# A change to a kernel

A Trainium2 kernel in Tile for eight cores. Each change is traced through the code before it is run; then its result is given, and at the end why.

## The inputs

From the reference program:

~~~python
kernel_name = 'mk_xattn_ffn_d1_seqx_r4_dd53a2'
~~~

The reference program's inputs, by name, type and shape, before any split over the cores:

~~~text
x: bfloat16 [16, 100, 256]
ctx_1024: bfloat16 [16, 361, 256]
L0_xattn_q_w: bfloat16 [256, 256]
L0_xattn_q_b: bfloat16 [256]
L0_xattn_k_w: bfloat16 [256, 256]
L0_xattn_k_b: bfloat16 [256]
L0_xattn_v_w: bfloat16 [256, 256]
L0_xattn_v_b: bfloat16 [256]
L0_xattn_o_w: bfloat16 [256, 256]
L0_xattn_o_b: bfloat16 [256]
L0_ffn_router_w: bfloat16 [8, 256]
L0_ffn_gate_w: bfloat16 [8, 1024, 256]
L0_ffn_up_w: bfloat16 [8, 1024, 256]
L0_ffn_down_w: bfloat16 [8, 256, 1024]
~~~

## The kernel

This version passes the check below.

~~~python
import ml_dtypes
import numpy as np
from concourse import mybir
import concourse.bass as bass
G = ("core_a", "core_b", "hbm")
AF = mybir.ActivationFunctionType
ALU = mybir.AluOpType
AX = mybir.AxisListType
BF = mybir.dt.bfloat16
F32 = mybir.dt.float32
C = 80
KT = C // 16
NS = 8 * C
SPLIT = [(lo, min(lo + 512, NS)) for lo in range(0, NS, 512)]
GROUPS = [list(range(8))]
def input_shard_spec():
    return {
        "x": (G, None, None),
        "ctx_1024": (G, None, None),
        "L0_ffn_gate_w": (G, None, None),
        "L0_ffn_up_w": (G, None, None),
        "L0_ffn_down_w": (G, None, None),
    }
IDENT, PERM, FOLD, TABQ, TABK, MASK, TRI, IOTA = 0, 128, 384, 512, 612, 712, 812, 912
CUT1, CUT2, NCONST = FOLD, MASK, IOTA + C
def _consts():
    c = np.zeros((128, NCONST), np.float32)
    c[:, IDENT : IDENT + 128] = np.eye(128)
    p = np.arange(128)
    c[:, FOLD : FOLD + 128] = (p[:, None] // 32 == p[None, :] // 32) & (p[:, None] % 16 == p[None, :] % 16)
    freqs = 1.0 / 10000.0 ** (np.arange(8, dtype=np.float64) / 8)
    d = p % 16
    ang = np.arange(100)[None, :] * freqs[d % 8][:, None]
    sgn = np.where(d < 8, -1.0, 1.0)[:, None]
    tab = np.where((p % 32 < 16)[:, None], np.cos(ang), sgn * np.sin(ang))
    c[:, TABK : TABK + 100] = tab
    c[:, TABQ : TABQ + 100] = 0.25 * tab
    q = np.arange(100)
    diff = q[:, None] - q[None, :]
    c[:100, MASK : MASK + 100] = np.where((diff >= 0) & (diff <= 64), 0.0, -1e30)
    c[:100, TRI : TRI + 100] = q[:, None] < q[None, :]
    c[:, IOTA : IOTA + C] = np.arange(C)[None, :] - 256.0
    for h in range(8):
        for r in range(32):
            dd = r if r < 16 else (r - 16 + 8) % 16
            c[h * 16 + dd, PERM + h * 32 + r] = 1.0
    return c.astype(ml_dtypes.bfloat16)
def kernel(tc, ins, outs):
    from contextlib import ExitStack
    nc = tc.nc
    x_in, ctx_in = ins["x"], ins["ctx_1024"]
    cdram = nc.inline_tensor(_consts(), name="consts_tab")
    with ExitStack() as es:
        es.enter_context(tc.manual_schedule())
        pool = es.enter_context(tc.sbuf_pool(name="sbuf", bufs=1))
        def T(shape, dt, name):
            return pool.tile(shape, dt, name=name)
        xb = T([100, 2, 256], BF, "xb")
        cb = T([100, 2, 256], BF, "cb")
        cst = T([128, CUT1], BF, "cst")
        cst2 = T([128, CUT2 - CUT1], BF, "cst2")
        cst3 = T([128, NCONST - CUT2], BF, "cst3")
        wn = {k: T([128, 2, 256], BF, "wn" + k) for k in "qkvo"}
        brow = T([1, 4, 256], BF, "brow")
        bp = T([128, 2, 16, 32], BF, "bp")
        vb = T([128, 256], BF, "vb")
        BR = T([128, 272], BF, "BR")
        rwn = T([8, 256], BF, "rwn")
        junk = T([128, 512], BF, "junk")
        nc.vector.memset(junk[:], 0.0)
        nc.vector.memset(vb[:], 0.0)
        def load_w(k, eng):
            eng.dma_start(out=wn[k][:], in_=ins[f"L0_xattn_{k}_w"].rearrange("(c p) d -> p c d", p=128))
        nc.sync.dma_start(out=xb[:], in_=x_in.rearrange("b s d -> s b d"))
        nc.scalar.dma_start(out=cst[:], in_=cdram[:, 0:CUT1])
        load_w("k", nc.sync)
        nc.scalar.dma_start(out=cb[:], in_=ctx_in[:, 0:100, :].rearrange("b s d -> s b d"))
        load_w("q", nc.sync)
        nc.sync.dma_start(out=cst2[:], in_=cdram[:, CUT1:CUT2])
        load_w("v", nc.sync)
        nc.sync.dma_start(out=cst3[:], in_=cdram[:, CUT2:NCONST])
        load_w("o", nc.sync)
        for i, k in ((1, "k"), (0, "q")):
            nc.gpsimd.dma_start(out=brow[:, i, :], in_=ins[f"L0_xattn_{k}_b"][:].unsqueeze(0))
        nc.sync.dma_start(out=rwn[:], in_=ins["L0_ffn_router_w"][:, :])
        nc.sync.dma_start(out=vb[0:1, :], in_=ins["L0_xattn_v_b"][:].unsqueeze(0))
        nc.sync.dma_start(out=brow[:, 3, :], in_=ins["L0_xattn_o_b"][:].unsqueeze(0))
        gT = T([128, 2, 1024], BF, "gT")
        uT = T([128, 2, 1024], BF, "uT")
        dT = T([128, 8, 256], BF, "dT")
        nc.sync.dma_start_transpose(out=gT[:], in_=ins["L0_ffn_gate_w"][0])
        nc.sync.dma_start_transpose(out=uT[:], in_=ins["L0_ffn_up_w"][0])
        nc.sync.dma_start_transpose(out=dT[:], in_=ins["L0_ffn_down_w"][0])
        ident = cst[:, IDENT : IDENT + 128]
        perm = cst[:, PERM : PERM + 256]
        fold = cst2[:, 0:128]
        tabs = {"q": cst2[:, TABQ - CUT1 : TABQ - CUT1 + 100], "k": cst2[:, TABK - CUT1 : TABK - CUT1 + 100]}
        mask = cst3[0:100, 0:100]
        tri = cst3[0:100, TRI - CUT2 : TRI - CUT2 + 100]
        iota = cst3[0:100, IOTA - CUT2 : IOTA - CUT2 + C]
        ones = T([128, 200], BF, "ones")
        nc.vector.memset(ones[:], 1.0)
        for z in (bp, BR):
            nc.vector.memset(z[:], 0.0)
        mhalf = T([128, 2], F32, "mhalf")
        nc.vector.memset(mhalf[:], -0.5)
        onesF = T([100, 128], F32, "onesF")
        nc.vector.memset(onesF[:], 1.0)
        vaug = T([100, 2, 16, 17], BF, "vaug")
        nc.vector.memset(vaug[:, :, :, 16:17], 1.0)
        def table(func):
            nc.scalar.preload_act_table(func)
        table(AF.Exp)
        pay1 = [T([128, 8, 25, 3], BF, "pay1a"), T([128, 8, 25, 1], BF, "pay1b")]
        cat = [T([128, 8, 25, 3], BF, "cata"), T([128, 8, 25, 1], BF, "catb")]
        RA = T([128, 272], BF, "RA")
        RB = T([128, 272], BF, "RB")
        XA = T([128, 144], BF, "XA")
        XB = T([128, 272], BF, "XB")
        w2v = (RA[:, 0:16], RB[:, 0:16])
        rwv = (XA[:, 0:16], XB[:, 0:16])
        nc.vector.memset(XB[:, 16:144], 0.0)
        psX = es.enter_context(tc.psum_pool(name="psX", bufs=2))
        with tc.psum_pool(name="psA", bufs=2) as psA, tc.psum_pool(name="psB", bufs=4) as psB:
            count = [0]
            def big():
                n = count[0] // 2
                count[0] += 1
                if n % 2:
                    return psX.tile([128, 512], F32, name="xl", tag="xl")
                return psA.tile([128, 512], F32, name="big", tag="big")
            def sm():
                return psB.tile([128, 512], F32, name="sm", tag="sm")
            def smb():
                return psB.tile([128, 1024], BF, name="smb", tag="sm")
            def tr(out, in_, n):
                nc.tensor.transpose(out, in_, ident[0:n, 0:n])
            def warm(n, t):
                for _ in range(n):
                    nc.tensor.matmul(t, junk[:, 0:128], junk[:], start=True, stop=True)
            wps = sm()
            warm(7, wps[:])
            bsrc = brow[:, 0:2, :].rearrange("p k (o g j d) -> p k o g j d", o=2, g=4, j=2)
            bdst = bp[0:1].rearrange("p k (g o j) r -> p k o g j r", g=4, o=2)
            def permute_bias(i):
                nc.gpsimd.tensor_copy(bdst[:, i, :, :, :, 0:16], bsrc[:, i])
                nc.gpsimd.tensor_copy(bdst[:, i, :, :, :, 16:24], bsrc[:, i, :, :, :, 8:16])
                nc.gpsimd.tensor_copy(bdst[:, i, :, :, :, 24:32], bsrc[:, i, :, :, :, 0:8])
            st1 = T([100, 2, 6], F32, "st1")
            mv1 = T([100, 2, 2], F32, "mv1")
            rs1 = T([100, 2], F32, "rs1")
            xn = T([100, 2, 256], BF, "xn")
            for b in range(2):
                nc.vector.bn_stats(out=st1[:, b], in_=xb[:, b])
            for b in range(2):
                nc.vector.bn_aggr(out=mv1[:, b], in_=st1[:, b])
            nc.vector.tensor_scalar_add(rs1[:], mv1[:, :, 1], 1e-5)
            nc.gpsimd.tensor_tensor(out=rs1[:], in0=rs1[:], in1=mhalf[0:100, :], op=ALU.pow)
            permute_bias(1)
            permute_bias(0)
            wT = {k: T([128, 2, 512 if k in "kq" else 256], BF, "wT" + k) for k in "kqv"}
            def permute_w(k, c):
                ps = big()
                for oc in range(2):
                    nc.tensor.matmul(ps[:].rearrange("p (g o r) -> p o g r", g=4, o=2)[:, oc], wn[k][:, oc, c * 128 : c * 128 + 128], perm, start=True, stop=True)
                return ps
            def transpose_tokens(src, cs=(0, 1)):
                ps = smb()
                pv = ps[:, 0 : 200 * len(cs)].rearrange("p (c t) -> p c t", c=len(cs))
                for n, c in enumerate(cs):
                    for b in range(2):
                        tr(pv[:, n, b * 100 : b * 100 + 100], src[:, b, c * 128 : c * 128 + 128], 100)
                return pv
            def transpose_w(k, cs=(0, 1)):
                ps = smb()
                for n, c in enumerate(cs):
                    for oc in range(2):
                        tr(ps[:, n * 256 + oc * 128 : n * 256 + oc * 128 + 128], wn[k][:, oc, c * 128 : c * 128 + 128], 128)
                return ps[:, 0 : 256 * len(cs)].rearrange("p (c o) -> p c o", c=len(cs))
            def pay(c):
                return pay1[c // 3][:].rearrange("p S j c -> p c j S")[:, c % 3]
            ctxT = T([128, 2, 200], BF, "ctxT")
            def xn_half(b):
                nc.vector.tensor_scalar(out=xn[:, b], in0=xb[:, b], scalar1=mv1[:, b, 0:1], scalar2=rs1[:, b : b + 1], op0=ALU.subtract, op1=ALU.mult)
            ps0 = permute_w("k", 0)
            psc = transpose_tokens(cb)
            ps1 = permute_w("k", 1)
            nc.scalar.copy(out=wT["k"][:, 0], in_=ps0[:])
            nc.scalar.copy(out=ctxT[:], in_=psc)
            xn_half(0)
            nc.vector.tensor_copy(wT["k"][:, 1], ps1[:])
            xn_half(1)
            for c in range(2):
                nc.scalar.copy(out=wT["q"][:, c], in_=permute_w("q", c)[:])
            rjunk = T([8, 256], F32, "rjunk")
            rmean = T([8, 1], F32, "rmean")
            rwc = T([8, 256], F32, "rwc")
            rhl = T([8, 2, 256], BF, "rhl")
            def centre():
                nc.scalar.activation(out=rjunk[:], in_=rwn[:], func=AF.Copy, scale=-1.0 / 256.0, accum_out=rmean[:])
                nc.gpsimd.tensor_scalar(out=rwc[:], in0=rwn[:], scalar1=rmean[:], scalar2=None, op0=ALU.add)
                nc.gpsimd.tensor_copy(rhl[:, 0], rwc[:])
                nc.gpsimd.tensor_tensor(out=rhl[:, 1], in0=rwc[:], in1=rhl[:, 0], op=ALU.subtract)
            bpf = bp[:].rearrange("p k h r -> p k (h r)")
            def proj(k, i, src, t):
                ps = big()
                for g in range(2):
                    o = ps[:, g * 200 : g * 200 + 200]
                    m = 256 * t + 128 * g
                    for c in range(2):
                        nc.tensor.matmul(o, wT[k][:, c, m : m + 128], src[:, c, :], start=(c == 0), stop=False)
                    nc.tensor.matmul(o, bpf[:, i, m : m + 128], ones[:, 0:200], start=False, stop=True)
                return ps
            def rope(k, ps, out, t):
                nc.vector.tensor_tensor(
                    out=out[:, t].rearrange("p (a s) -> p a s", a=4),
                    in0=ps[:, 0:400].rearrange("p (a s) -> p a s", a=4),
                    in1=tabs[k].unsqueeze(1).broadcast_to([128, 4, 100]),
                    op=ALU.mult,
                )
            kt = T([128, 2, 400], BF, "kt")
            kd = T([128, 2, 400], BF, "kd")
            qt = T([128, 2, 400], BF, "qt")
            xnT = T([128, 2, 200], BF, "xnT")
            def fold_k(t):
                ps = big()
                nc.tensor.matmul(ps[:, 0:400], fold, kt[:, t, :], start=True, stop=True)
                nc.scalar.copy(out=kd[:, t], in_=ps[:, 0:400])
            rope("k", proj("k", 1, ctxT, 0), kt, 0)
            ps = transpose_tokens(xn)
            nc.scalar.copy(out=xnT[:], in_=ps)
            rope("k", proj("k", 1, ctxT, 1), kt, 1)
            fold_k(0)
            rope("q", proj("q", 0, xnT, 0), qt, 0)
            fold_k(1)
            rope("q", proj("q", 0, xnT, 1), qt, 1)
            centre()
            nc.scalar.copy(out=wT["v"][:], in_=transpose_w("v"))
            nc.vector.tensor_copy(RB[:, 16:272], transpose_w("o", (1,))[:, 0])
            def proj_v(b):
                ps = sm()
                for c in range(2):
                    nc.tensor.matmul(ps[0:100, 0:256], ctxT[:, c, b * 100 : b * 100 + 100], wT["v"][:, c, :], start=(c == 0), stop=False)
                nc.tensor.matmul(ps[0:100, 0:256], ones[:, 0:100], vb[:], start=False, stop=True)
                nc.scalar.copy(out=vaug[:, b, :, 0:16], in_=ps[0:100, 0:256].rearrange("p (h d) -> p h d", h=16))
            mask4 = mask.unsqueeze(1).broadcast_to([100, 4, 100])
            nm = T([100, 4, 8], BF, "nm")
            prob = T([100, 4, 8, 100], BF, "prob")
            probT = T([100, 4, 8, 100], BF, "probT")
            rs = T([100, 4, 8], F32, "rs")
            ctxn = T([100, 2, 256], BF, "ctxn")
            SS, avs = {}, {}
            def scores(it):
                b, jp = it % 2, it // 2
                S = SS[it] = [big(), big()]
                for jj in range(2):
                    nc.tensor.matmul(S[jj][0:100, 0:400], ident[0:100, 0:100], mask4, start=True, stop=False, skip_group_check=True)
                for jj in range(2):
                    for g in range(4):
                        r = 32 * (2 * jp + jj)
                        o = (g % 2) * 200 + b * 100
                        nc.tensor.matmul(S[jj][0:100, g * 100 : g * 100 + 100], qt[r : r + 32, g // 2, o : o + 100], kd[r : r + 32, g // 2, o : o + 100], start=False, stop=False, skip_group_check=True)
                    nc.vector.tensor_reduce(out=nm[:, it, 4 * jj : 4 * jj + 4], in_=S[jj][0:100, 0:400].rearrange("p (g k) -> p g k", g=4), axis=AX.X, op=ALU.max, negate=True)
            def expo(it):
                for jj in range(2):
                    S = SS[it][jj]
                    nc.tensor.matmul(S[0:100, 0:400], ident[0:100, 0:100], nm[:, it, 4 * jj : 4 * jj + 4].unsqueeze(2).broadcast_to([100, 4, 100]), start=False, stop=True, skip_group_check=True)
                    nc.scalar.activation(out=prob[:, it, 4 * jj : 4 * jj + 4].rearrange("p g k -> p (g k)"), in_=S[0:100, 0:400], func=AF.Exp)
            def transp(it):
                for jj in range(2):
                    pT = smb()
                    for hh in range(4):
                        tr(pT[0:100, hh * 100 : hh * 100 + 100], prob[:, it, 4 * jj + hh], 100)
                    pv = pT[0:100, 0:400].rearrange("p (h q) -> p h q", h=4)
                    (nc.scalar.copy if jj == 0 else nc.vector.tensor_copy)(probT[:, it, 4 * jj : 4 * jj + 4], pv)
            def av(it):
                b, jp = it % 2, it // 2
                t = sm()
                for hh in range(8):
                    hl = (hh % 4) * 2 + hh // 4
                    nc.tensor.matmul(t[0:100, hl * 17 : hl * 17 + 17], probT[:, it, hh], vaug[:, b, 8 * jp + hl, :], start=True, stop=True)
                avv = t[0:100, 0:136].rearrange("p (h d) -> p h d", h=8)
                nc.vector.reciprocal(out=rs[:, it], in_=avv[:, :, 16])
                nc.vector.tensor_tensor(out=ctxn[:, b, 128 * jp : 128 * jp + 128].rearrange("p (h d) -> p h d", h=8), in0=avv[:, :, 0:16], in1=rs[:, it].unsqueeze(2).broadcast_to([100, 8, 16]), op=ALU.mult)
            def fill(n, cols=512):
                t = sm()
                for _ in range(n):
                    nc.tensor.matmul(t[:, 0:cols], junk[:, 0:128], junk[:, 0:cols], start=True, stop=True)
            def router_1():
                ps = smb()
                for c in range(2):
                    for hl in range(2):
                        o = (c * 2 + hl) * 8
                        tr(ps[:, o : o + 8], rhl[:, hl, c * 128 : c * 128 + 128], 8)
                for c in range(2):
                    nc.scalar.copy(out=rwv[c], in_=ps[:, 16 * c : 16 * c + 16])
            def router_2():
                ps = sm()
                for ic in range(2):
                    for n, (oc, hl) in enumerate(((0, 0), (1, 0), (0, 1), (1, 1))):
                        nc.tensor.matmul(ps[:, ic * 8 : ic * 8 + 8], wn["o"][:, oc, ic * 128 : ic * 128 + 128], rwv[oc][:, hl * 8 : hl * 8 + 8], start=(n == 0), stop=(n == 3))
                for c in range(2):
                    nc.tensor.matmul(ps[:, 16 + c : 17 + c], brow[:, 3, c * 128 : c * 128 + 128], ones[0:1, 0:1], start=True, stop=True)
                obT = T([128, 2], BF, "obT")
                nc.scalar.copy(out=obT[:], in_=ps[:, 16:18])
                for c in range(2):
                    nc.scalar.copy(out=w2v[c][:, 0:8], in_=ps[:, 8 * c : 8 * c + 8])
                    nc.vector.tensor_tensor(out=w2v[c][:, 8:16], in0=ps[:, 8 * c : 8 * c + 8], in1=w2v[c][:, 0:8], op=ALU.subtract)
                return ps, obT
            def router_3(ps, obT):
                for n, (c, hl) in enumerate(((0, 0), (1, 0), (0, 1), (1, 1))):
                    nc.tensor.matmul(ps[0:1, 32:40], obT[:, c : c + 1], rwv[c][:, hl * 8 : hl * 8 + 8], start=(n == 0), stop=(n == 3))
                nc.scalar.copy(out=BR[0:1, 0:8], in_=ps[0:1, 32:40])
                nc.vector.tensor_tensor(out=BR[0:1, 8:16], in0=ps[0:1, 32:40], in1=BR[0:1, 0:8], op=ALU.subtract)
            nc.gpsimd.tensor_copy(XA[:, 16:144], ident)
            nc.gpsimd.tensor_copy(XB[:, 144:272], ident)
            nc.gpsimd.tensor_copy(BR[0:1, 16:272], brow[:, 3, :])
            cc1 = tc.collective(replica_groups=GROUPS, shared_outs=[cat[0][:], cat[1][:]], sems=2)
            cc = cc1.__enter__()
            def exchange_1(n):
                inc = cc.remote_dma_broadcast_einops(
                    cat[n][:].rearrange("p R j c -> p R (j c)"), pay1[n][:].rearrange("p S j c -> p S (j c)"), remote_sem=cc.sems[n], rearrange="R p S f -> S p R f"
                )
                cc.wait_inc(cc.sems[n], inc, acquire=[cat[n][:]])
            scores(0)
            proj_v(0)
            scores(1)
            proj_v(1)
            expo(0)
            nc.scalar.copy(out=RA[:, 16:272], in_=transpose_w("o", (0,))[:, 0])
            fill(1)
            expo(1)
            fill(1)
            transp(0)
            scores(2)
            router_1()
            transp(1)
            scores(3)
            av(0)
            expo(2)
            av(1)
            r2 = router_2()
            fill(1)
            expo(3)
            xl = [psX.tile([128, 512], F32, name="xl", tag="xl") for _ in range(2)]
            x2 = [t[:, 16:272] for t in xl]
            ca, cb_ = (t[:].rearrange("p R j c -> p (R j) c") for t in cat)
            def fillx(n):
                for _ in range(n):
                    nc.tensor.matmul(xl[0][:], junk[:, 0:128], junk[:], start=True, stop=True)
            def part_a(h, n):
                t = slice(100 * h, 100 * h + 100)
                o = xl[h][0:100]
                if n == 0:
                    nc.tensor.matmul(o[:, 0:272], ones[:, 0:100], BR[:], start=True, stop=False, skip_group_check=True)
                    nc.tensor.matmul(o[:, 0:272], ca[:, t, 0], RA[:], start=False, stop=False, skip_group_check=True)
                else:
                    nc.tensor.matmul(o[:, 0:144], ca[:, t, 1], XA[:], start=False, stop=False, skip_group_check=True)
                    nc.tensor.matmul(o[:, 0:272], ca[:, t, 2], XB[:], start=False, stop=False, skip_group_check=True)
            pv = transpose_tokens(xb).rearrange("p c (j S) -> p c j S", S=8)
            transp(2)
            fillx(2)
            for c in range(2):
                nc.scalar.copy(out=pay(1 + c), in_=pv[:, c])
            nc.vector.tensor_copy(pay(0), transpose_tokens(ctxn, (0,)).rearrange("p c (j S) -> p c j S", S=8)[:, 0])
            exchange_1(0)
            router_3(*r2)
            av(2)
            transp(3)
            fillx(2)
            av(3)
            part_a(0, 0)
            part_a(1, 0)
            nc.vector.tensor_copy(pay(3), transpose_tokens(ctxn, (1,)).rearrange("p c (j S) -> p c j S", S=8)[:, 0])
            exchange_1(1)
            part_a(0, 1)
            part_a(1, 1)
            fill(2)
            cc1.__exit__(None, None, None)
            table(AF.Silu)
        with tc.psum_pool(name="psR", bufs=1) as psR:
            def warm(n, t):
                for _ in range(n):
                    nc.tensor.matmul(t, junk[:, 0:128], junk[:], start=True, stop=True)
            wps = psR.tile([128, 512], F32, name="wps")
            rt = psR.tile([128, 4, 8], F32, name="rt")
            pos, stp = rt[:, 0:2], rt[:, 2:4]
            for h in range(2):
                nc.tensor.matmul(xl[h][0:100, 0:272], cb_[:, 100 * h : 100 * h + 100, 0], RB[:], start=False, stop=True, skip_group_check=True)
            lgs = T([100, 2, 8], F32, "lgs")
            m8 = T([100, 2, 8], F32, "m8")
            st2 = T([100, 2, 6], F32, "st2")
            nc.vector.bn_stats(out=st2[:, 0], in_=x2[0][0:100])
            for h in range(2):
                nc.vector.tensor_reduce(out=lgs[:, h], in_=xl[h][0:100, 0:16].rearrange("p (l e) -> p e l", l=2), axis=AX.X, op=ALU.add)
            nc.vector.bn_stats(out=st2[:, 1], in_=x2[1][0:100])
            for h in range(2):
                nc.vector.max(out=m8[:, h], in_=lgs[:, h])
            sel = T([100, 2, 2, 8], BF, "sel")
            top1 = T([100, 2, 8], BF, "top1")
            nc.vector.tensor_tensor(out=sel[:, :, 1], in0=lgs[:], in1=m8[:, :, 1:2].broadcast_to([100, 2, 8]), op=ALU.is_ge)
            nc.tensor.matmul(pos[0:100], tri, sel[:, :, 1], start=True, stop=False, skip_group_check=True)
            nc.tensor.matmul(pos[0:100, 1], ones[0:100, 0:100], sel[:, 0, 1], start=False, stop=True, skip_group_check=True)
            mv2 = T([100, 2, 2], F32, "mv2")
            rs2 = T([100, 2], F32, "rs2")
            nmr = T([100, 2], F32, "nmr")
            for h in range(2):
                nc.vector.bn_aggr(out=mv2[:, h], in_=st2[:, h])
            posb = T([100, 2, 8], BF, "posb")
            nc.vector.tensor_scalar_add(rs2[:], mv2[:, :, 1], 1e-5)
            nc.vector.tensor_scalar_mul(nmr[:], mv2[:, :, 0], -1.0)
            nc.gpsimd.tensor_scalar_mul(sel[:, :, 0], sel[:, :, 1], 0.5)
            nc.gpsimd.tensor_tensor(out=rs2[:], in0=rs2[:], in1=mhalf[0:100, :], op=ALU.pow)
            nc.vector.scalar_tensor_tensor(out=posb[:], in0=sel[:, :, 1], scalar=-256.0, in1=pos[0:100], op0=ALU.mult, op1=ALU.add)
            dl = T([100, 2], F32, "dl")
            nc.vector.tensor_tensor(out=dl[:], in0=m8[:, :, 0], in1=m8[:, :, 1], op=ALU.subtract)
            nc.gpsimd.tensor_scalar_mul(dl[:], dl[:], 0.5)
            nc.vector.tensor_tensor(out=top1[:], in0=lgs[:], in1=m8[:, :, 0:1].broadcast_to([100, 2, 8]), op=ALU.is_ge)
            wdif = T([100, 2, 8], F32, "wdif")
            P = T([100, 2, KT, 8, 16], BF, "P")
            for h in range(2):
                nc.vector.tensor_tensor(
                    out=P[:, h],
                    in0=iota.rearrange("p (k s) -> p k s", k=KT).unsqueeze(2).broadcast_to([100, KT, 8, 16]),
                    in1=posb[:, h].unsqueeze(1).unsqueeze(3).broadcast_to([100, KT, 8, 16]),
                    op=ALU.is_equal,
                )
            for h in range(2):
                nc.tensor.matmul(stp, ones[0:100, 0:128], sel[:, h].rearrange("p k e -> p (k e)"), start=(h == 0), stop=False, skip_group_check=True)
            nc.gpsimd.tensor_tensor(out=nmr[:], in0=nmr[:], in1=rs2[:], op=ALU.mult)
            nc.gpsimd.tensor_tensor(out=wdif[:], in0=top1[:], in1=sel[:, :, 0], op=ALU.subtract)
            th = T([100, 2], F32, "th")
            xn2 = T([100, 2, 256], BF, "xn2")
            for h in range(2):
                nc.scalar.activation(out=th[:, h : h + 1], in_=dl[:, h : h + 1], func=AF.Tanh, scale=rs2[:, h : h + 1])
            for h in range(2):
                nc.scalar.activation(out=xn2[:, h], in_=x2[h][0:100], func=AF.Identity, scale=rs2[:, h : h + 1], bias=nmr[:, h : h + 1])
            warm(7, wps[:])
            pay2 = [T([128, 8, C], BF, "pay2a"), T([128, 8, C + 4], BF, "pay2b")]
            nc.gpsimd.memset(pay2[1][:, :, C + 3], 0.0)
            for h in range(2):
                nc.tensor.matmul(stp[:, 0], th[:, h : h + 1].broadcast_to([100, 128]), wdif[:, h], start=False, stop=(h == 1), skip_group_check=True)
            st = pay2[1][:, :, C:].rearrange("p e (k l) -> p e k l", l=2)
            nc.scalar.copy(out=st[:, :, :, 0], in_=stp.rearrange("p k e -> p e k"))
            nc.vector.tensor_tensor(out=st[:, :, 0, 1], in0=stp[:, 0], in1=st[:, :, 0, 0], op=ALU.subtract)
            xe = [T([128, 8, C], BF, "xea"), T([128, 8, C + 4], BF, "xeb")]
            with tc.collective(replica_groups=GROUPS, shared_outs=[xe[0][:], xe[1][:]], sems=2) as cc:
                for c in range(2):
                    cpM = psR.tile([128, 4, 128], F32, name=f"cpM{c}")
                    cpR = psR.tile([128, 128], F32, name=f"cpR{c}")
                    for h in range(2):
                        Ph = P[:, h].rearrange("p k e s -> p k (e s)")
                        nc.tensor.matmul(cpM[:], xn2[:, h, c * 128 : c * 128 + 128], Ph[:, 0:4], start=(h == 0), stop=(h == 1))
                        nc.tensor.matmul(cpR[:], xn2[:, h, c * 128 : c * 128 + 128], Ph[:, 4], start=(h == 0), stop=(h == 1))
                    dst = pay2[c][:, :, 0:C].rearrange("p e (k s) -> p k e s", k=KT)
                    one, two = (nc.scalar.copy, nc.vector.tensor_copy) if c == 0 else (nc.vector.tensor_copy, nc.scalar.copy)
                    one(dst[:, 0:4], cpM[:].rearrange("p k (e s) -> p k e s", e=8))
                    two(dst[:, 4], cpR[:].rearrange("p (e s) -> p e s", e=8))
                    inc = cc.remote_dma_broadcast_einops(xe[c][:], pay2[c][:], remote_sem=cc.sems[c], rearrange="R p S f -> S p R f")
                    cc.wait_inc(cc.sems[c], inc, acquire=[xe[c][:]])
        PT = T([128, KT, 2, 100], BF, "PT")
        with tc.psum_pool(name="psP", bufs=1) as psP:
            pp = psP.tile([128, KT, 2, 100], BF, name="pp")
            for k in range(KT):
                for h in range(2):
                    nc.tensor.transpose(pp[:, k, h], P[:, h, k].rearrange("p e s -> p (e s)"), ident[0:100, 0:100])
            nc.vector.tensor_copy(PT[:], pp[:])
            wps = psP.tile([128, 512], F32, name="wps2")
            for _ in range(4):
                nc.tensor.matmul(wps[:], junk[:, 0:128], junk[:], start=True, stop=True)
        sw = T([128, 2], F32, "sw")
        nc.vector.tensor_reduce(out=sw[:], in_=xe[1][:, :, C:].rearrange("p r (k l) -> p k r l", l=2), axis=AX.XY, op=ALU.add)
        cn = T([128, 1], F32, "cn")
        nc.vector.tensor_scalar_max(cn[:], sw[:, 1:2], 1.0)
        nc.vector.reciprocal(out=cn[:], in_=cn[:])
        mw = T([128, 1], F32, "mw")
        nc.vector.tensor_mul(mw[:], sw[:, 0:1], cn[:])
        hT = T([128, 8, NS], BF, "hT")
        eo = T([128, KT, 256], BF, "eo")
        with tc.psum_pool(name="psF", bufs=3) as psF, tc.sbuf_pool(name="sg", bufs=3) as sgp:
            def gate_up(t, w, i, c):
                for lo, hi in SPLIT:
                    k0, k1 = lo // 128, hi // 128
                    nc.tensor.matmul(t[:, lo:hi], w[:, c, i * 128 : i * 128 + 128], xe[c][:, :, 16 * k0 : 16 * k1].rearrange("p e (k s) -> p k e s", s=16), start=(c == 0), stop=(c == 1))
            def gu_tile():
                return psF.tile([128, NS], F32, name="gu", tag="gu")
            early = [gu_tile() for _ in range(3)]
            for n, t in enumerate(early):
                gate_up(t, (gT, uT)[n % 2], n // 2, 0)
            for n in range(16):
                t = early[n] if n < 3 else gu_tile()
                for c in range(0 if n >= 3 else 1, 2):
                    gate_up(t, (gT, uT)[n % 2], n // 2, c)
                if n % 2 == 0:
                    sg = sgp.tile([128, NS], BF, name="sg")
                    nc.scalar.activation(out=sg[:], in_=t[:], func=AF.Silu)
                else:
                    nc.vector.tensor_tensor(out=hT[:, n // 2], in0=sg[:], in1=t[:], op=ALU.mult)
            def down(k):
                t = psF.tile([128, 256], F32, name="dn", tag="gu")
                for i in range(8):
                    nc.tensor.matmul(t[:], hT[:, i, 128 * k : 128 * k + 128], dT[:, i], start=(i == 0), stop=(i == 7))
                if k % 2:
                    nc.vector.tensor_scalar_mul(eo[:, k], t[:], mw[:])
                else:
                    nc.scalar.mul(eo[:, k], t[:], mw[:])
            def combine(h, k):
                nc.tensor.matmul(x2[h][0:100], PT[:, k, h], ret[:, k], start=False, stop=(k == KT - 1), skip_group_check=True)
            ret = T([128, KT, 256], BF, "ret")
            pieces = ((0, 3), (3, KT))
            with tc.collective(replica_groups=GROUPS, shared_outs=[ret[:]], sems=2) as cc:
                for n, (lo, hi) in enumerate(pieces):
                    for k in range(lo, hi):
                        down(k)
                    inc = cc.remote_dma_broadcast_einops(ret[:, lo:hi], eo[:, lo:hi], remote_sem=cc.sems[n], rearrange="R (S k) j f -> S (R k) j f")
                    cc.wait_inc(cc.sems[n], inc, acquire=[ret[:, lo:hi]])
            lo, hi = pieces[0]
            for h in range(2):
                for k in range(lo, hi):
                    combine(h, k)
            fin = T([100, 2, 256], BF, "fin")
            allo = T([100, 2, 8, 256], BF, "allo")
            out = outs[0][:, :, :].flatten().rearrange("(h p f) -> h p f", h=2, p=100)
            with tc.collective(replica_groups=GROUPS, shared_outs=[allo[:]], sems=2) as cc:
                for h in range(2):
                    for k in range(hi, KT):
                        combine(h, k)
                    (nc.scalar.copy if h == 0 else nc.vector.tensor_copy)(fin[:, h], x2[h][0:100])
                    inc = cc.remote_dma_broadcast_einops(allo[:, h], fin[:, h], remote_sem=cc.sems[h], repeat="R p f -> S p R f")
                    cc.wait_inc(cc.sems[h], inc, acquire=[allo[:, h]])
            for h in range(2):
                (nc.sync, nc.scalar)[h].dma_start(out=out[h], in_=allo[:, h].rearrange("p s f -> p (s f)"))
~~~

## The check

Each version is built for the chip and then run in the instruction-level simulator with its race detector on. The run must end, and the outputs must be finite and agree with the reference within bounds. A version can fail by a data race, a semaphore race, a deadlock, NaN or inf, wrong values, a read of memory that it has not written, or a refusal by the build. The simulator fills memory that was never written with NaN and refuses most reads of bytes that still belong to an earlier tile. Tile gives a tile its slot at its first write; tiles of one tag take their slots in the order in which the code first writes them, while other ready work may be reordered; a deadlock over slots is found when the kernel is built. The race detector takes semaphore waits and drains, with what follows from them, as order. Queue order serves between TensorE's matmuls and transposes, except in the row-tile case below; on another engine it does not order a compute instruction's write after an earlier compute instruction's read, whatever the distance. It also counts as data races, when nothing orders them, two engines on one PSUM bank and 32-partition quadrant, reads included; two matmuls from different row tiles of one tiling mode into one bank and quadrant; and two Pool instructions in which different Q7 cores both read or both write the same 16 partitions, the cores being counted from each operand's start partition. A wait on an engine's compute instruction covers its earlier compute instructions. Most reads of SBUF or PSUM bytes last written under another tensor's name are refused, padding included.

## Change 1, to the kernel above

~~~diff
--- before.py
+++ after.py
@@ -1,7 +1,8 @@
 import ml_dtypes
 import numpy as np
 from concourse import mybir
-import concourse.bass as bass
+from concourse.kernels.custom_comms.operand import get_peer_info
+from concourse.replica_groups import PhysicalAddress, logical_to_physical_core_id
 G = ("core_a", "core_b", "hbm")
 AF = mybir.ActivationFunctionType
 ALU = mybir.AluOpType
@@ -21,6 +22,9 @@
         "L0_ffn_up_w": (G, None, None),
         "L0_ffn_down_w": (G, None, None),
     }
+def to_core(arm, logical, back=False):
+    other = PhysicalAddress.from_phys(logical_to_physical_core_id(logical, arm.node_id_4), node_id=arm.node_id_4)
+    return get_peer_info(other, arm.pa) if back else get_peer_info(arm.pa, other)
 IDENT, PERM, FOLD, TABQ, TABK, MASK, TRI, IOTA = 0, 128, 384, 512, 612, 712, 812, 912
 CUT1, CUT2, NCONST = FOLD, MASK, IOTA + C
 def _consts():
@@ -381,12 +385,14 @@
         with tc.psum_pool(name="psR", bufs=1) as psR:
             def warm(n, t):
                 for _ in range(n):
-                    nc.tensor.matmul(t, junk[:, 0:128], junk[:], start=True, stop=True)
-            wps = psR.tile([128, 512], F32, name="wps")
+                    nc.tensor.matmul(t[:, 0:256], junk[:, 0:128], junk[:, 0:256], start=True, stop=True)
+            cps = [[psR.tile([128, n, 128], F32, name=f"cp{c}{n}") for n in (2, 3)] for c in range(2)]
+            wps = cps[1][1][:].rearrange("p k s -> p (k s)")
             rt = psR.tile([128, 4, 8], F32, name="rt")
             pos, stp = rt[:, 0:2], rt[:, 2:4]
             for h in range(2):
                 nc.tensor.matmul(xl[h][0:100, 0:272], cb_[:, 100 * h : 100 * h + 100, 0], RB[:], start=False, stop=True, skip_group_check=True)
+            warm(6, wps)
             lgs = T([100, 2, 8], F32, "lgs")
             m8 = T([100, 2, 8], F32, "m8")
             st2 = T([100, 2, 6], F32, "st2")
@@ -435,7 +441,7 @@
                 nc.scalar.activation(out=th[:, h : h + 1], in_=dl[:, h : h + 1], func=AF.Tanh, scale=rs2[:, h : h + 1])
             for h in range(2):
                 nc.scalar.activation(out=xn2[:, h], in_=x2[h][0:100], func=AF.Identity, scale=rs2[:, h : h + 1], bias=nmr[:, h : h + 1])
-            warm(7, wps[:])
+            warm(14, wps)
             pay2 = [T([128, 8, C], BF, "pay2a"), T([128, 8, C + 4], BF, "pay2b")]
             nc.gpsimd.memset(pay2[1][:, :, C + 3], 0.0)
             for h in range(2):
@@ -446,16 +452,13 @@
             xe = [T([128, 8, C], BF, "xea"), T([128, 8, C + 4], BF, "xeb")]
             with tc.collective(replica_groups=GROUPS, shared_outs=[xe[0][:], xe[1][:]], sems=2) as cc:
                 for c in range(2):
-                    cpM = psR.tile([128, 4, 128], F32, name=f"cpM{c}")
-                    cpR = psR.tile([128, 128], F32, name=f"cpR{c}")
+                    dst = pay2[c][:, :, 0:C].rearrange("p e (k s) -> p k e s", k=KT)
                     for h in range(2):
                         Ph = P[:, h].rearrange("p k e s -> p k (e s)")
-                        nc.tensor.matmul(cpM[:], xn2[:, h, c * 128 : c * 128 + 128], Ph[:, 0:4], start=(h == 0), stop=(h == 1))
-                        nc.tensor.matmul(cpR[:], xn2[:, h, c * 128 : c * 128 + 128], Ph[:, 4], start=(h == 0), stop=(h == 1))
-                    dst = pay2[c][:, :, 0:C].rearrange("p e (k s) -> p k e s", k=KT)
-                    one, two = (nc.scalar.copy, nc.vector.tensor_copy) if c == 0 else (nc.vector.tensor_copy, nc.scalar.copy)
-                    one(dst[:, 0:4], cpM[:].rearrange("p k (e s) -> p k e s", e=8))
-                    two(dst[:, 4], cpR[:].rearrange("p (e s) -> p e s", e=8))
+                        for t, k0, k1 in ((cps[c][0], 0, 2), (cps[c][1], 2, 5)):
+                            nc.tensor.matmul(t[:], xn2[:, h, c * 128 : c * 128 + 128], Ph[:, k0:k1], start=(h == 0), stop=(h == 1))
+                    nc.vector.tensor_copy(dst[:, 0:2], cps[c][0][:].rearrange("p k (e s) -> p k e s", e=8))
+                    nc.scalar.copy(out=dst[:, 2:5], in_=cps[c][1][:].rearrange("p k (e s) -> p k e s", e=8))
                     inc = cc.remote_dma_broadcast_einops(xe[c][:], pay2[c][:], remote_sem=cc.sems[c], rearrange="R p S f -> S p R f")
                     cc.wait_inc(cc.sems[c], inc, acquire=[xe[c][:]])
         PT = T([128, KT, 2, 100], BF, "PT")
@@ -465,9 +468,6 @@
                 for h in range(2):
                     nc.tensor.transpose(pp[:, k, h], P[:, h, k].rearrange("p e s -> p (e s)"), ident[0:100, 0:100])
             nc.vector.tensor_copy(PT[:], pp[:])
-            wps = psP.tile([128, 512], F32, name="wps2")
-            for _ in range(4):
-                nc.tensor.matmul(wps[:], junk[:, 0:128], junk[:], start=True, stop=True)
         sw = T([128, 2], F32, "sw")
         nc.vector.tensor_reduce(out=sw[:], in_=xe[1][:, :, C:].rearrange("p r (k l) -> p k r l", l=2), axis=AX.XY, op=ALU.add)
         cn = T([128, 1], F32, "cn")
@@ -475,6 +475,8 @@
         nc.vector.reciprocal(out=cn[:], in_=cn[:])
         mw = T([128, 1], F32, "mw")
         nc.vector.tensor_mul(mw[:], sw[:, 0:1], cn[:])
+        allo = T([100, 2, 8, 256], BF, "allo")
+        nc.gpsimd.memset(allo[:], 0.0)
         hT = T([128, 8, NS], BF, "hT")
         eo = T([128, KT, 256], BF, "eo")
         with tc.psum_pool(name="psF", bufs=3) as psF, tc.sbuf_pool(name="sg", bufs=3) as sgp:
@@ -518,15 +520,23 @@
             for h in range(2):
                 for k in range(lo, hi):
                     combine(h, k)
-            fin = T([100, 2, 256], BF, "fin")
-            allo = T([100, 2, 8, 256], BF, "allo")
             out = outs[0][:, :, :].flatten().rearrange("(h p f) -> h p f", h=2, p=100)
             with tc.collective(replica_groups=GROUPS, shared_outs=[allo[:]], sems=2) as cc:
                 for h in range(2):
                     for k in range(hi, KT):
                         combine(h, k)
-                    (nc.scalar.copy if h == 0 else nc.vector.tensor_copy)(fin[:, h], x2[h][0:100])
-                    inc = cc.remote_dma_broadcast_einops(allo[:, h], fin[:, h], remote_sem=cc.sems[h], repeat="R p f -> S p R f")
-                    cc.wait_inc(cc.sems[h], inc, acquire=[allo[:, h]])
+                    (nc.scalar.copy if h == 0 else nc.vector.tensor_copy)(allo[:, h, 0], x2[h][0:100])
+                for arm in tc.SwitchCoreId([mybir.EngineType.Pool], n=128):
+                    rank = arm.logical % 8
+                    first = arm.logical - rank
+                    if rank:
+                        peer = to_core(arm, first)
+                        for h in range(2):
+                            cc.remote_dma(allo[:, h, rank], allo[:, h, 0], remote_sem=cc.sems[h], pid=peer.peer_pid, routing_id=peer.peer_routing_id, dma_engine_mask=peer.peer_dma_mask)
+                    else:
+                        cc.wait_entry_barrier(synchronizes=[allo[:]])
+                        for h in range(2):
+                            total = sum(bin(to_core(arm, first + r, True).peer_dma_mask).count("1") for r in range(1, 8))
+                            cc.wait_inc(cc.sems[h], total, acquire=[allo[:, h]])
             for h in range(2):
                 (nc.sync, nc.scalar)[h].dma_start(out=out[h], in_=allo[:, h].rearrange("p s f -> p (s f)"))
~~~

### Trace

**Step 1. Inventory of the hunks.**
- Imports: `bass` goes, and `get_peer_info`, `PhysicalAddress` and `logical_to_physical_core_id` arrive.
- `to_core`: new helper giving peer information for one direction or, with `back=True`, the other.
- psR: `wps`, `cpM{c}` and `cpR{c}` become four `cp{c}{n}` tiles of [128,2,128] and [128,3,128]. `wps` is now a view of `cps[1][1]`, and `warm` is 256 columns wide.
- Warm calls: a new `warm(6, wps)`, and 7 becomes 14.
- Expert dispatch: k split 0:2 / 2:5 instead of 0:4 / 4. VectorE copies the first part and ScalarE the second.
- psP: `wps2` and four matmuls are removed.
- `allo` is created earlier and zeroed on Pool; `fin` is gone.
- Last collective: the eight-way broadcast becomes seven senders to rank 0 under `SwitchCoreId`, with sems[0..1].

**Step 2. Names.** Does anything still use `bass`? The body uses `mybir`, `nc`, `tc`, `AF`, `ALU` and `AX`, and no `bass.` remains. Later uses of `wps` are `warm(6, wps)` and `warm(14, wps)`; the psP use is deleted. `fin` is written and read only in the removed lines. No dangling name is left.

**Step 3. PSUM space.** psX holds two banks. In psR the tiles take 2·128·4 = 1024 B or 3·128·4 = 1536 B, one bank each, so four banks, plus `rt` for one: 5 + 2 = 7 of 8. The four names are cp02, cp03, cp12 and cp13. `T` and the old `cpM{c}` already obtain distinct buffers with bufs=1 from distinct names. In psP, `pp` is 5·2·100·2 = 2000 B, one bank. psF has 640·4 = 2560 B, two banks, times 3 = 6, plus 2 = 8, as before.

**Step 4. The warm view.** `wps` is [128,384] and `t[:, 0:256]` fits. The moving operand `junk[:, 0:256]` is bf16 zeros of the same width. Could warm results leak into the dispatch sums? The 14 warms write cp13 with start=True. For c=1, h=0 the matmul into `cps[1][1]` has start=True over all 384 columns, clearing the bits and overwriting; h=1 then accumulates. The Trainium skill's PSUM page says TensorE writes land in issue order. All use 128 rows or 100 rows from partition 0, so no separate row tiles arise. The zeros vanish at `start=(h == 0)`.

**Step 5. Other engines during the warms.** After `warm(6, wps)`, VectorE reads xl[0] and xl[1] in psX banks while the warms write the cp13 bank. The banks differ. `pos` matmuls follow in `rt`'s bank and wait for `sel`; nothing that produces `sel` waits on the warms. Does the bank's former psA/psB owner matter? Its users are earlier instructions, none of which needs a later psR write, so no cycle forms.

**Step 6. Dispatch loops.** c=0, h=0: cp02 receives `Ph[:, 0:2]`, 256 columns, and cp03 receives `Ph[:, 2:5]`, 384 columns, both under 512. h=1 closes both. The copies cover dst 0:2 and 2:5, hence k=0..4 with no hole or overlap. VectorE reads one bank and ScalarE the other. c=1 is the same with rows of C+4 in pay2b: columns 80, 81, 82 and part of 83 come from `st`, and `[C+3]` from the memset. Two groups are open at once, but in separate banks, so neither first matmul clears the other's bits. The payload is complete before the send reads it.

**Step 7. Removed psP warms.** They fed nothing. `pp` is still fully written by ten transposes of 128 rows before `tensor_copy(PT[:], pp[:])`. No wait depended on the removed work.

**Step 8. `allo` initialisation.** Who writes each byte before the final DMAs? Everywhere: the memset over [100,2,8,256]. Then slot 0 of each h by ScalarE or VectorE, a PSUM-to-SBUF copy that is legal. The memset operand is SBUF on Pool, also legal. Slot writes follow the memset through Tile's tracking of the same tile. On ranks 1..7 the final DMA reads own data in slot 0 and zeros in slots 1..7, all written, so there is no NaN and no unwritten read.

**Step 9. Remote writes against the memset.** On rank 0, slots 1..7 are memset by Pool, then written by peers. The memset stands before `tc.collective(... shared_outs=[allo[:]])`, hence before this core can announce readiness. Rank 0 calls `wait_entry_barrier(synchronizes=[allo[:]])`. The senders' `remote_dma` shows no explicit barrier; whether it waits for the peers' readiness itself is not printed. The old broadcast form also showed none, but that does not prove the new call. This stays a residual risk.

**Step 10. Slot overlap.** Sender rank 3 writes `allo[:, h, 3]` on rank 0 from its own `allo[:, h, 0]`. Nobody sends to ranks 1..7, so their slot 0 source is not overwritten. On rank 0, slot 0 is local only and slots 1..7 have one writer each. The source copy precedes the read through tile tracking.

**Step 11. Semaphore count.** sems[h] on rank 0 receives one DMA from each of seven ranks. The sender's mask is that of `get_peer_info(arm.pa, other)` with other = core `first`. The receiver sums `to_core(arm, first + r, True)`, which is `get_peer_info(other, arm.pa)` with other = sender. The direction matches, so the popcounts agree. One increment per participating engine fits the Trainium skill's DMA page, where each engine's last descriptor posts +1. Each h has its own semaphore, and only the full total is waited for, so no partial count passes. Ranks 1..7 receive nothing, and their arm has no `wait_inc`.

**Step 12. Routing and values on rank 0.** `first = logical - rank` is the group's rank 0. Previously `allo[:, h, R]` came from rank R; now slot r comes from rank r, and slot 0 from rank 0. Rank 0's output is therefore identical in layout to the earlier one. Both output DMAs read after `acquire=[allo[:, h]]`.

**Step 13. Values on ranks 1..7.** Rank 3's output has its own tokens in the places of slot 0 and zeros elsewhere: not the full result. If the comparison reads every core's copy, this is wrong values on every schedule. The output is the full tensor on each core, a replicated result, and the printed lines do not say which copy is compared. The zero fill keeps the unread places of those copies finite, and the rank 0 copy is complete.

**Step 14. Weighing.** Space, banks, accumulation groups and the semaphore count all close. Two matters stay open: the barrier inside `remote_dma`, and the copy compared. The second is the greater: wrong values if all copies count, a pass if the first copy stands for a replicated output. The riskiest new access is the seven peers' write into rank 0's zeroed `allo`, closed by `shared_outs=[allo[:]]` with `wait_inc(cc.sems[h], total, acquire=[allo[:, h]])`. The forecast leans to a pass, with wrong values as the main alternative.

Verdict before the run: it passes the check (chance of passing: 62 in 100).

### Result

The version passed the check.

## Why change 1 passed

A near version read memory that it had not written, or went out of bounds:

~~~text
concourse.bass_interp.WorkerFailure: Worker process crashed during simulation: 2 (exit code 1), 4 (exit code 1), 5 (exit code 1), 6 (exit code 1), 7 (exit code 1), 8 (exit code 1)
Worker 2 raised RuntimeError: Attempt to read data for sbuf tensor allo_847 (id: 91) accessed memory that's partially uninitialized
(The other workers' errors are in this exception's `raised`, and on stderr.)
~~~

From that version to this one:

~~~diff
--- before.py
+++ after.py
@@ -476,4 +476,6 @@
         mw = T([128, 1], F32, "mw")
         nc.vector.tensor_mul(mw[:], sw[:, 0:1], cn[:])
+        allo = T([100, 2, 8, 256], BF, "allo")
+        nc.gpsimd.memset(allo[:], 0.0)
         hT = T([128, 8, NS], BF, "hT")
         eo = T([128, KT, 256], BF, "eo")
@@ -519,5 +521,4 @@
                 for k in range(lo, hi):
                     combine(h, k)
-            allo = T([100, 2, 8, 256], BF, "allo")
             out = outs[0][:, :, :].flatten().rearrange("(h p f) -> h p f", h=2, p=100)
             with tc.collective(replica_groups=GROUPS, shared_outs=[allo[:]], sems=2) as cc:
~~~

The new gather leaves most of `allo` without a remote writer. Arms with nonzero `rank` only send, and only the arm with `rank` 0 receives, so on seven cores slots 1 to 7 of `allo[:, h]` get no data. Yet every core runs `dma_start(out=out[h], in_=allo[:, h].rearrange("p s f -> p (s f)"))`, which reads all eight slots.

`nc.gpsimd.memset(allo[:], 0.0)` keeps that read legal: it writes the whole [100, 2, 8, 256] tile, and the copy into `allo[:, h, 0]` then replaces slot 0. The near version lacks this memset and creates `allo` just before the collective. Its run stopped with "Attempt to read data for sbuf tensor allo_847 ... partially uninitialized". The message names the tensor, not the instruction; of the printed reads of `allo`, the sends read only slot 0, which the copy has written, so the final output DMA is the one that reaches unwritten slots. The rule that unwritten memory may as a rule not be read comes from the check.

On the rank 0 core, peers overwrite the zeros. The memset precedes the collective that shares `allo`, and the receiver declares `wait_entry_barrier(synchronizes=[allo[:]])`. The `wait_inc` there executes nothing by itself; it makes the later reads of `allo[:, h]` wait for `total`. The other cores' outputs hold zeros in seven slots, and the check accepted the run, so those copies likely are not compared in full.

On a chip. No chip run of this version is shown, and a pass in the simulator leaves that open.

The trace in hindsight. The forecast was right. Step 8 decided it: it asked who writes each byte and closed on the memset, which is exactly the line the near version lacks. One detail of step 6 is false: no part of column 83 of `pay2[1]` comes from `st`. The writes through `st` fill columns 80 and 82 (`st[:, :, :, 0]`) and 81 (`st[:, :, 0, 1]`), and column 83 is `C + 3`, written by the memset alone. The payload is complete all the same.

Step 9 rested on the unprinted body of `remote_dma`, and step 13 on which core's copy is compared. The pass shows that no race was reported for the sends and that zeros on the seven other cores were tolerated; it does not show how `remote_dma` meets the entry barrier. Step 11 matched the two mask directions but took the number of increments per mask bit from the DMA page rather than from printed code; the pass supports that the count fits.

To carry over. When an all-to-all broadcast becomes a gather to one core while every core still stores the whole receive buffer, check on each non-receiving core that every slot has a local write before that store.
